# A change to a kernel

A Trainium2 kernel in raw Bass for eight cores. Each change is traced through the code before it is run; then its result is given, and at the end why.

## The inputs

From the reference program:

~~~python
kernel_name = 'mk_seq_preln_d1_jaxref_r8_b2f98b'
_drawn_inputs = setup_inputs
def setup_inputs(seed: int=0):
    np.random.seed(seed)
    _w = jnp.asarray
    def _L0_attn_setup():
        import jax, jax.numpy as jnp
        import numpy as np
        N_HEADS = 32
        ROPE_THETA = 10000.0
        def _rope_cos_sin(sl, head_dim, dtype):
            inv_freq = 1.0 / ROPE_THETA ** (jnp.arange(0, head_dim, 2, dtype=jnp.float32) / head_dim)
            pos = jnp.arange(sl, dtype=jnp.float32)
            freqs = pos[:, None] * inv_freq[None, :]
            emb = jnp.concatenate([freqs, freqs], axis=-1)
            return (jnp.cos(emb).astype(dtype), jnp.sin(emb).astype(dtype))
        def _rotate_half(x):
            h = x.shape[-1] // 2
            return jnp.concatenate([-x[..., h:], x[..., :h]], axis=-1)
        key = jax.random.key(seed)
        ks = jax.random.split(key, 5)
        bs, sl, hs = (2, 256, 512)
        scale = hs ** (-0.5)
        return {'hidden_states': jax.random.normal(ks[0], (bs, sl, hs), jnp.float32), 'wq': jax.random.normal(ks[1], (hs, hs), jnp.float32) * scale, 'wk': jax.random.normal(ks[2], (hs, hs), jnp.float32) * scale, 'wv': jax.random.normal(ks[3], (hs, hs), jnp.float32) * scale, 'wo': jax.random.normal(ks[4], (hs, hs), jnp.float32) * scale}
    _L0_attn_in = _L0_attn_setup()
    def _L0_ffn_setup():
        import jax, jax.numpy as jnp
        import numpy as np
        import math
        B, S, IN, OUT = (4, 256, 512, 512)
        E, R, K = (8, 64, 128)
        SCALE = 64.0 / 64.0
        MULTIPLIER = 1.0
        key = jax.random.key(seed)
        ks = jax.random.split(key, 6)
        return {'x': jax.random.normal(ks[0], (B, S, IN), jnp.float32), 'W_org': jax.random.normal(ks[1], (OUT, IN), jnp.float32) * 0.02, 'lora_down': jax.random.normal(ks[2], (E, IN, R), jnp.float32) * 0.02, 'lora_up': jax.random.normal(ks[3], (E, R, OUT), jnp.float32) * 0.02, 'lora_keys': jax.random.normal(ks[4], (E, K), jnp.float32), 'Wq': jax.random.normal(ks[5], (K, IN), jnp.float32) * 0.02}
    _L0_ffn_in = _L0_ffn_setup()
    _d = {'L0_attn_hidden_states': _L0_attn_in['hidden_states'], 'L0_attn_wq': _L0_attn_in['wq'], 'L0_attn_wk': _L0_attn_in['wk'], 'L0_attn_wv': _L0_attn_in['wv'], 'L0_attn_wo': _L0_attn_in['wo'], 'L0_ffn_W_org': _L0_ffn_in['W_org'], 'L0_ffn_lora_down': _L0_ffn_in['lora_down'], 'L0_ffn_lora_up': _L0_ffn_in['lora_up'], 'L0_ffn_lora_keys': _L0_ffn_in['lora_keys'], 'L0_ffn_Wq': _L0_ffn_in['Wq']}
    _x0 = _d['L0_attn_hidden_states']
    _d['L0_attn_hidden_states'] = jax.random.normal(jax.random.fold_in(jax.random.key(seed), 1), (2, 1024, 512), dtype=_x0.dtype)
    del _x0
    return _d
def setup_inputs(seed=0):
    import zlib
    import numpy as np
    out = dict(_drawn_inputs(seed))
    spreads = {}
    factors = {'L0_ffn_lora_keys': 23.6, 'L0_ffn_Wq': 27.221}
    for name, (base, spread) in spreads.items():
        noise = np.random.default_rng([zlib.crc32(name.encode()), seed]).standard_normal(out[name].shape)
        drawn = base * np.exp(spread * noise) if base else spread * noise
        out[name] = jnp.asarray(drawn.astype(out[name].dtype))
    for name, factor in factors.items():
        out[name] = (out[name] * factor).astype(out[name].dtype)
    return out
~~~

## The kernel

This version passes the check below. Parts that the changes do not touch are left out, as marked.

~~~python
from contextlib import ExitStack
import concourse.bass as bass
from concourse import mybir
ALU = mybir.AluOpType
ACT = mybir.ActivationFunctionType
AX = mybir.AxisListType
F32 = mybir.dt.float32
F32R = mybir.dt.float32r
BF16 = mybir.dt.bfloat16
P = 128
CORES = 8
HEADS = 32
THETA = 10000.0
EPS = 1e-5
EXPERTS, RANK, KEY = 8, 64, 128
EARLY_BLOCKS = {1: [(0, 0)], 2: [(0, 1)], 3: [(1, 0)], 4: [(1, 1)], 9: [(0, 2)], 10: [(1, 2)], 11: [(2, 0), (2, 1)]}
DMA = 16
def wait(eng, sem, value):
    if value > 0:
        eng.wait_ge(sem, value)
class Sizes:
    def __init__(s, seq, dim):
        s.S, s.D = seq, dim
        s.HD = dim // HEADS
        s.HALF = s.HD // 2
        s.DC = dim // P
        s.CT = 512
        s.NC = seq // s.CT
        s.TT = s.CT // P
        s.KT = seq // P
        s.SG = HEADS // 16
# ... lines 32 to 42 stand in the diff
    pe.matmul(out, a_hi, b_lo, start=False, stop=False, **how)
    return pe.matmul(out, a_lo, b_hi, start=False, stop=last, **how)
NEWTON_STEPS = 4
def rsqrt_newton(dve, small, s_step, base, s_sqrt, roots):
# ... lines 47 to 50 left out
    dve.tensor_tensor(t, t, v, ALU.mult).then_inc(s_step, 1)
    dve.wait_ge(s_step, base + 2)
    dve.scalar_tensor_tensor(out=t, in0=t, scalar=0.25, in1=h, op0=ALU.mult, op1=ALU.add).then_inc(s_step, 1)
    dve.wait_ge(s_step, base + 3)
    dve.reciprocal(r, t).then_inc(s_step, 1)
    dve.wait_ge(s_step, base + 4)
# ... lines 57 to 95 stand in the diff
        s.s_neg = sem("neg_steps")
        s.s_rows = [sem(f"neg_rows_loaded{n}") for n in range(z.NC)]
        def tiles(qc):
# ... lines 99 to 116 stand in the diff
            if kind == "turn":
                s.turn_at[g, what] = k
        s.last_tile = {(g, t[0]): k for k, (kind, g, t) in enumerate(s.items) if kind == "tile"}
    def slot(s, g, step):
        lo, hi = s.span[g]
        early = s.LEFT if (g, step) == (0, 0) else 0
        return min(lo + s.SLOTS[step], hi) - early, min(lo + s.SLOTS[step + 1], hi)
    def fill(s, pe, banks, lo, hi):
        z = s.z
        for k in range(lo, hi):
            kind, g, what = s.items[k]
            par, bank = g % 2, banks[k % 3]
# ... lines 129 to 148 stand in the diff
    def take(s, dve, banks, lo, hi):
        z = s.z
        for k in range(lo, hi):
            kind, g, what = s.items[k]
# ... lines 153 to 163 stand in the diff
            else:
                for j in range(heads):
                    scores = bank[:, j * width:(j + 1) * width]
                    ins = dve.tensor_tensor_reduce(out=scores, in0=scores, in1=s.c["causal"][:, z.CT - width:],
                                                   scale=1.0, scalar=-3e38, op0=ALU.add, op1=ALU.max,
                                                   accum_out=to[:, j:j + 1])
                ins.then_inc(s.s_taken, 1)
# ... lines 171 to 183 stand in the diff
        s.all = sb("values", [P, z.NC, z.G, z.TT, z.GH * z.HD], F32)
        s.group = [sb(f"v_group{n}", [P, z.KT, z.GH, 2 * z.HD], F32) for n in range(2)]
        s.s_ones = sem("v_ones_ready")
        s.s_group = sem("v_group_chunk_ready")
    def copy(s, pool, g, chunk):
        z = s.z
# ... lines 190 to 195 stand in the diff
    def __init__(s, nc, z, c, sb, sem):
        s.z, s.c = z, c
        s.LAST = z.G // 2 - 1
        s.raw = sb("out_raw", [P, z.NC, z.CT], F32)
        s.sums = sb("sums", [P, z.GH * z.S // P], F32)
# ... lines 201 to 203 left out
        s.inv_last = sb("last_inverse_sums", [P, z.TT, z.GH], F32)
        s.attn_last = sb("last_attn_turned", [P, z.TT, z.GH, z.HD], F32)
        s.hi = sb("attn_hi", [P, z.DC, z.S], F32R)
        s.lo = sb("attn_lo", [P, z.DC, z.S], F32R)
# ... lines 208 to 218 left out
        s.s_rows = sem("last_attn_turned_back")
# ... lines 220 to 223 left out
    def rows_out(s, sp, g):
        sp.wait_ge(s.s_raw, s.z.NC * (g + 1))
        sp.dma_start(s.bounce[g].rearrange("h r t -> (h r) t"),
                     s.raw[:, :, :].rearrange("p c t -> p (c t)")).then_inc(s.s_bounce, DMA)
    def rows_in(s, sp, g):
        z, half = s.z, 64 * (g % 2)
        sp.wait_ge(s.s_bounce, DMA * (g + 1))
        wait(sp, s.s_back, DMA * g)
        sp.dma_start(s.sums[:, :], s.bounce[g][:, z.HD].rearrange("h (x y) -> h x y", x=P // z.GH)).then_inc(s.s_sums, DMA)
        wait(sp, s.s_div, g // 2)
        sp.dma_start(s.num[half:half + 64, :], s.bounce[g][:, 0:z.HD]).then_inc(s.s_num, DMA)
# ... lines 235 to 240 left out
    def inverse_in(s, sp, g):
        z, half = s.z, 64 * (g % 2)
# ... lines 243 to 268 left out
    def turn_last(s, pe, chunk, bank):
        z = s.z
        pe.wait_ge(s.s_raw, z.NC * (z.G - 1) + chunk + 1)
        for t in range(z.TT):
            mm = pe.transpose(bank[:, t * P:(t + 1) * P], s.raw[:, chunk, t * P:(t + 1) * P], s.c["ident"][:, :])
        mm.then_inc(s.s_turned, 1)
    def divide_last(s, dve, chunk, bank):
        z = s.z
        rows = bank[:, :].rearrange("p (t h r) -> p t h r", t=z.TT, h=z.GH)
# ... lines 278 to 284 left out
    def turn_back(s, pe, chunk, bank):
        pe.wait_ge(s.s_last, chunk + 1)
        for t in range(s.z.TT):
            mm = pe.matmul(bank[64:, t * P:(t + 1) * P], s.attn_last[:, t].rearrange("p h f -> p (h f)"), s.c["ident"][:, :],
# ... lines 289 to 300 left out
def project_tile(pe, z, c, finish, bank, n, blocks):
    cols = slice(n * P, (n + 1) * P)
    for k in blocks:
        pe.wait_ge(finish.s_lo, k + 1 + (n // z.TT + 1 if k == finish.LAST else 0))
        mm = exact_product(pe, bank, finish.hi[:, k, cols], finish.lo[:, k, cols], c["wo_hi"][:, k], c["wo_lo"][:, k],
                           k == 0, k == finish.LAST, skip_group_check=True)
    return mm
def layer_kernel(nc, z, x, w_in, rope, w_o, w_org, down_t, up, keys_t, wq, out):
    with ExitStack() as keep:
        def sb(name, shape, dt):
            return keep.enter_context(nc.sbuf_tensor(name, shape, dt))
        def sem(name):
            return keep.enter_context(nc.semaphore(name))
        c = {
            "ident": sb("ident", [P, P], F32),
            "ident_b": sb("ident_b", [P, P], BF16),
# ... lines 317 to 321 left out
        stacks = Stacks(nc, z, sb, sem)
        row_max = RowMax(nc, z, c, stacks, sb, sem)
        values = Values(z, sb, sem)
        project_phase(nc, z, c, x, w_in, rope, stacks, row_max, values)
        for name, blocks, width in (("wo", z.DC, z.D), ("down", z.ER, z.D), ("w_org", 1, z.D), ("up", z.ER, P),
                                    ("wq", 1, z.D), ("keys", 1, EXPERTS)):
# ... lines 328 to 333 left out
        singles = [keep.enter_context(nc.psum_tensor(f"bank{n}", [P, z.CT], F32)) for n in range(4, 8)]
        attention_phase(nc, z, c, x, (w_o, down_t, w_org, up, wq, keys_t), stacks, row_max, values, finish, pairs, singles)
        banks = [pair[:, n] for pair in pairs for n in range(2)] + [bank[:, :] for bank in singles]
        ffn_phase(nc, z, c, values, finish, banks, out)
def project_phase(nc, z, c, x, w_in, rope, stacks, row_max, values):
    NU = z.NU
    QKC = 2 * z.D
    with ExitStack() as ctx:
        def sb(name, shape, dt):
# ... lines 343 to 353 stand in the diff
        xlo = sb("xlo", [P, z.NC, z.DC, z.CT], F32R)
# ... lines 355 to 361 stand in the diff
        pt = ctx.enter_context(nc.psum_tensor("pt", [P, 2, z.DC, P], F32))
        pu = ctx.enter_context(nc.psum_tensor("pu", [P, 2, 2, z.CT], F32))
        pv = ctx.enter_context(nc.psum_tensor("pv", [P, z.D], F32))
        spare = ctx.enter_context(nc.psum_tensor("spare_bank", [P, z.CT], F32))
# ... lines 366 to 368 left out
        s_wlo = [sem(f"wlo_ready{n}") for n in range(3)]
# ... lines 370 to 373 left out
        s_xn = sem("xn_ready")
        s_tr = sem("transposed")
        s_xhi = sem("xhi_ready")
        s_xlo = sem("xlo_ready")
        s_unit = sem("unit_projected")
        s_v = sem("v_projected")
# ... lines 380 to 396 stand in the diff
        MAX_CUTS = [lo + (hi - lo) * n // CUTS for n in range(CUTS + 1)]
        block = ctx.enter_context(nc.Block())
        def late_slot(n):
# ... lines 400 to 403 left out
        def _(sp):
            def load_x(i):
                wait(sp, s_xn, z.TT * i)
                for t in range(z.TT):
                    row = i * z.CT + t * P
                    sp.dma_start(xin[:, t, :], x[row:row + P, :]).then_inc(s_x[t], DMA)
            def store_parts(i, p):
# ... lines 411 to 427 stand in the diff
                for k in range(z.DC):
                    sp.dma_start(wraw[k][:, cols], w_in[k * P:(k + 1) * P, cols]).then_inc(s_wraw[n], DMA)
                if n < z.NC:
                    sp.dma_start(table[:, n], rope[n]).then_inc(s_table[n], DMA)
            load_x(1)
            for p in range(NU - 1):
# ... lines 434 to 436 left out
            store_parts(0, NU - 1)
            store_parts(1, 0)
            store_parts(1, 1)
            for g in range(2):
                load_first_stacks(g, 1)
# ... lines 442 to 455 stand in the diff
            return buf[:, i, :, t * P:(t + 1) * P]
        @block.gpsimd
        def _(pool):
            pool.memset(c["ident"][:, :], 0.0).then_inc(s_setup, 1)
            pool.memset(c["ident_b"][:, :], 0.0).then_inc(s_setup, 1)
            pool.memset(c["causal"][:, :], 0.0).then_inc(s_setup, 1)
            pool.wait_ge(s_setup, 3)
            for m in (c["ident"], c["ident_b"]):
                pool.affine_select(out=m[:, :], in_=m[:, :], compare_op=ALU.not_equal, fill=1.0, base=0,
                                   pattern=[[-1, P]], channel_multiplier=1).then_inc(c["s_const"], 1)
            pool.affine_select(out=c["causal"][:, z.CT - P:], in_=c["causal"][:, z.CT - P:], compare_op=ALU.is_ge, fill=-3e38,
                               base=0, pattern=[[-1, P]], channel_multiplier=1).then_inc(c["s_const"], 1)
            def rotate(i):
                for u in range(NU):
# ... lines 470 to 476 stand in the diff
                    pool.tensor_tensor(ro[:, 1], pr[:, 2], pr[:, 3], ALU.add).then_inc(s_rot, 1)
                    if n:
                        rest_of(n - 1)
# ... lines 480 to 507 stand in the diff
        @block.scalar
        def _(act):
# ... lines 510 to 512 left out
            def upper(i, t):
                act.wait_ge(s_tr, z.TT * i + t + 1)
# ... lines 515 to 529 stand in the diff
            def whole_hi(n, blocks=range(z.DC)):
                act.wait_ge(s_wraw[n], DMA * z.DC)
                for k in blocks:
                    act.copy(whi[:, k, SECTIONS[n]], wraw[k][:, SECTIONS[n]]).then_inc(s_whi, 1)
# ... lines 534 to 542 left out
            for i in range(z.NC):
                for p in range(NU):
                    if i == 1 and p:
                        store_v(AFTER_UNIT[p - 1][0])
                    if i == 0 and p in (1, 2):
# ... lines 548 to 557 stand in the diff
                    row_max.load_rows(act, 0, 0)
        @block.vector
        def _(dve):
            def ln_stats(i):
                base = LN_STEPS * i
                for t in range(z.TT):
                    dve.wait_ge(s_x[t], DMA * (i + 1))
                    ins = dve.bn_stats(stats[:, t, :], xin[:, t, :])
# ... lines 566 to 572 left out
            def ln_apply(i):
                rsqrt_newton(dve, [small[:, n] for n in range(4)], s_ln, LN_STEPS * i + 3, s_sqrt, i + 1)
                wait(dve, s_tr, z.TT * i)
                for t in range(z.TT):
                    dve.tensor_scalar(xn[:, t, :], xin[:, t, :], mv[:, t, 0:1], small[:, 3, t:t + 1],
                                      ALU.subtract, ALU.mult).then_inc(s_xn, 1)
            def lower(i, t):
                dve.wait_ge(s_xhi, z.TT * i + t + 1)
                dve.tensor_tensor(x_tile(xlo, i, t), turned(i, t), x_tile(xhi, i, t).bitcast(F32),
                                  ALU.subtract).then_inc(s_xlo, 1)
            def products(i, u, half):
                n = NU * i + u
                a, b = pu[:, u % 2, 0, :], pu[:, u % 2, 1, :]
                if half == 0:
                    dve.wait_ge(s_unit, n + 1)
                    wait(dve, s_rot, 2 * n - 2)
                    dve.tensor_tensor(prod[:, u % 2, 0], a, table[:, i, 0], ALU.mult)
                    dve.tensor_tensor(prod[:, u % 2, 1], b, table[:, i, 1], ALU.mult).then_inc(s_prod, 1)
                else:
                    dve.tensor_tensor(prod[:, u % 2, 2], b, table[:, i, 0], ALU.mult)
                    dve.tensor_tensor(prod[:, u % 2, 3], a, table[:, i, 1], ALU.mult).then_inc(s_prod, 1)
            def units(i, first=0):
                dve.wait_ge(s_table[i], DMA)
                for u in range(first, NU):
# ... lines 597 to 599 left out
                        lower(1, 2 * u - 2)
                        lower(1, 2 * u - 1)
# ... lines 602 to 613 stand in the diff
                lower(0, t)
            ln_stats(1)
            dve.wait_ge(s_table[0], DMA)
# ... lines 617 to 621 left out
            row_max.take(dve, max_banks, MAX_CUTS[0], MAX_CUTS[-1])
        @block.tensor
        def _(pe):
            pe.wait_ge(c["s_const"], 3)
            def transpose(i, t):
                pe.wait_ge(s_xn, z.TT * i + t + 1)
                wait(pe, s_xlo, i * (z.TT + t - 1))
                for k in range(z.DC):
                    mm = pe.transpose(turned(i, t)[:, k, :], xn[:, t, k * P:(k + 1) * P], c["ident"][:, :])
                mm.then_inc(s_tr, 1)
            def first_half_unit(out, col):
# ... lines 633 to 635 left out
                for k in range(z.DC):
                    pe.wait_ge(s_wlo[0], k + 1)
                    pe.matmul(out, wlo[:, k, col], xhi[:, 0, k], start=False, stop=False)
                pe.wait_ge(s_xlo, z.TT)
                for k in range(z.DC):
                    mm = pe.matmul(out, whi[:, k, col], xlo[:, 0, k], start=False, stop=(k == z.DC - 1))
                return mm
            def unit(i, p):
                n, u = NU * i + p, ORDER[i][p]
                wait(pe, s_prod, 2 * n - 2)
                for half in range(2):
                    col = slice(u * 2 * P + half * P, u * 2 * P + (half + 1) * P)
                    if n == 0 and half == 0:
                        mm = first_half_unit(pu[:, 0, 0, :], col)
                        continue
                    for k in range(z.DC):
                        if i == 0 and half == 0 and u % z.SG == 0:
                            pe.wait_ge(s_wlo[u // z.SG], k + 1)
                        mm = exact_product(pe, pu[:, p % 2, half, :], whi[:, k, col], wlo[:, k, col],
                                           xhi[:, i, k], xlo[:, i, k], k == 0, k == z.DC - 1)
                mm.then_inc(s_unit, 1)
            def project_v(n, k):
# ... lines 658 to 664 left out
                mm = exact_product(pe, v_bank(n), x_tile(xhi, i, t)[:, k], x_tile(xlo, i, t)[:, k],
# ... lines 666 to 668 left out
            def fill_maxima(lo, hi):
                for k in range(lo, hi):
                    kind, _, what = row_max.items[k]
# ... lines 672 to 695 left out
def attention_phase(nc, z, c, x, weights, stacks, row_max, values, finish, st, singles):
    STEPS = [(qc, kb) for qc in range(z.NC) for kb in range(z.TT * (qc + 1))]
# ... lines 698 to 702 left out
    def q0(step):
        qc, kb = STEPS[step]
        return max(0, kb - z.TT * qc) * P
    with ExitStack() as ctx:
        def sb(name, shape, dt):
            return ctx.enter_context(nc.sbuf_tensor(name, shape, dt))
        def sem(name):
            return ctx.enter_context(nc.semaphore(name))
        qs, ks = stacks.q, stacks.k
# ... lines 712 to 726 left out
        def evacuate(eng, copy, g, qc):
            eng.wait_ge(s_pv, NS * g + (z.TT if qc == 0 else NS))
            wait(eng, finish.s_bounce, DMA * g)
            copy(finish.raw[:, qc, :], po[:, :]).then_inc(finish.s_raw, 1)
        @block.sync
        def _(sp):
            def load_stacks(g, tc):
                last_reader = NS - 1 if tc else NS - 1 - z.TT
                wait(sp, s_qk, 2 * (NS * (g - 2) + last_reader + 1))
                stacks.load(sp, g, tc)
            def load_residual():
                sp.wait_ge(values.s_group, z.NC * z.G)
                sp.dma_start(values.residual(), x.rearrange("(t p) d -> p t d", p=P)).then_inc(c["s_residual"], DMA)
            for g in range(z.G):
                if 0 < g < z.G - 1:
                    load_stacks(g + 1, 1)
                if g > 0:
                    finish.rows_out(sp, g - 1)
                    finish.rows_in(sp, g - 1)
# ... lines 746 to 752 stand in the diff
                    finish.inverse_out(sp, g - 1)
                    finish.inverse_in(sp, g - 1)
            load_residual()
        @block.gpsimd
        def _(pool):
            def mask(g, step):
                pool.wait_ge(s_exp, 2 * (NS * g + step) + 2)
                t = probs[step % RING][:, :, 0:P]
                pool.affine_select(out=t, in_=t, compare_op=ALU.is_ge, fill=0.0, base=0,
                                   pattern=[[0, z.GH], [1, P]], channel_multiplier=-1).then_inc(s_mask, 1)
            def split_rest(name, k):
                pool.wait_ge(s_hi, pieces.index((name, k)) + 1)
                pool.tensor_tensor(c[name + "_lo"][:, k], c[name][:, k], c[name + "_hi"][:, k].bitcast(F32),
                                   ALU.subtract).then_inc(s_lo, 1)
            for g in range(z.G):
                pair = (g - 3) // 2
                for step in range(NS):
                    if step in MASKED:
                        mask(g, step)
                    if step == 3 and g + 1 < z.G:
                        wait(pool, s_pv, NS * g)
# ... lines 774 to 783 left out
        def _(act):
            def exps(g, step, pair):
                n = NS * g + step
                w = z.CT - q0(step)
                wait(act, s_pv, n - RING + 1)
                act.wait_ge(s_qk, 2 * n + pair + 1)
                act.activation(probs[step % RING][:, 2 * pair:2 * pair + 2, 0:w], st[pair][:, :, 0:w],
                               ACT.Exp, scale=z.HD ** -0.5).then_inc(s_exp, 1)
            for g in range(z.G):
                pair = (g - 3) // 2
                for step in range(NS):
# ... lines 795 to 806 left out
                    if step == 3 and g in SPLIT:
                        act.wait_ge(c["s_weights"], DMA * len(WEIGHTS))
                        for name, k in SPLIT[g]:
                            act.copy(c[name + "_hi"][:, k], c[name][:, k]).then_inc(s_hi, 1)
            evacuate(act, act.copy, z.G - 1, 1)
        @block.vector
        def _(dve):
# ... lines 814 to 831 left out
        def _(pe):
            def scores(g, step, pair):
# ... lines 834 to 845 stand in the diff
                qc, kb = STEPS[step]
                pe.wait_ge(s_exp, 2 * n + 2)
                if step in MASKED:
                    pe.wait_ge(s_mask, len(MASKED) * g + MASKED.index(step) + 1)
                if kb == 0:
                    wait(pe, finish.s_raw, z.NC * g + qc)
                    if qc == 0:
                        pe.wait_ge(values.s_group, z.NC * (g + 1))
                for h in range(z.GH):
                    mm = pe.matmul(po[32 * h:32 * h + 32, q0(step):], vg[g % 2][:, kb, h, :],
                                   probs[step % RING][:, h, 0:z.CT - q0(step)],
                                   start=(kb == 0), stop=(kb == z.TT * (qc + 1) - 1))
                mm.then_inc(s_pv, 1)
            def fill_up(step):
# ... lines 860 to 863 left out
                for n, k in EARLY_BLOCKS.get(step, ()):
                    if k == 0:
                        pe.wait_ge(row_max.s_taken, len(row_max.items))
                        if early[n] is turned:
# ... lines 868 to 878 stand in the diff
                    row_max.fill(pe, max_banks, lo, a)
                    scores(g, step, 1)
                    row_max.fill(pe, max_banks, a, d)
# ... lines 882 to 885 left out
                    row_max.fill(pe, max_banks, d, hi)
                    if g == z.G - 1:
# ... lines 888 to 890 left out
def ffn_phase(nc, z, c, values, finish, bank, out):
    ER = z.ER
    NT = z.KT
    BT = z.TT
# ... lines 895 to 897 left out
    with ExitStack() as ctx:
        def sb(name, shape, dt):
            return ctx.enter_context(nc.sbuf_tensor(name, shape, dt))
        def sem(name):
            return ctx.enter_context(nc.semaphore(name))
# ... lines 903 to 908 left out
        xn, ot, w_t = c["wo"], c["down"][:, 0:z.NC, :], c["down"][:, z.NC, :]
# ... lines 910 to 921 left out
        py = [bank[n] for n in (7, 5, 6, 4, 2, 3, 0, 1)]
# ... lines 923 to 929 left out
        s_ones = sem("ones_set")
# ... lines 931 to 934 left out
        s_xn = sem("xn2_ready")
        s_tr = sem("transposed2")
# ... lines 937 to 948 left out
        s_wlo = sem("w_ffn_lo_ready")
# ... lines 950 to 1097 left out
        def _(pe):
# ... lines 1099 to 1103 left out
            def transpose(n):
                pe.wait_ge(s_xn, n + 1)
                wait(pe, s_xlo, n - BT + 1)
                for k in range(z.DC):
                    mm = pe.transpose(turns[n % BT][:, k, :], xn[:, n % BT, k * P:(k + 1) * P], c["ident"][:, :])
                mm.then_inc(s_tr, 1)
# ... lines 1110 to 1112 left out
                pe.matmul(pout[chunk][:, at:at + P], row_tile(n)[:, 0:P], c["ident"][:, :],
                          start=(at == 0), stop=False, skip_group_check=True)
# ... lines 1115 to 1132 left out
            for n in range(LATE, NT):
                pe.wait_ge(s_xn, n + 1)
                for k in range(z.DC):
                    mm = pe.matmul(psum[:, k:k + 1], xn[:, n % BT, k * P:(k + 1) * P], ones_column,
# ... lines 1137 to 1140 left out
            for k in range(z.DC):
                mm = pe.matmul(scores, total[:, k:k + 1], gate_w[:, k], start=(k == 0), stop=(k == z.DC - 1))
# ... lines 1143 to 1148 left out
            for r in range(ER):
                pe.wait_ge(s_ulo, r + 1)
                mm = exact_product(pe, pd, up_hi[:, r], up_lo[:, r], down[0][:, r], down[1][:, r], r == 0, r == ER - 1)
# ... lines 1152 to 1156 left out
            for chunk, cols in enumerate(HALVES):
                for k in range(z.DC):
                    if chunk == 0:
                        pe.wait_ge(s_wlo, k + 1)
                    mm = exact_product(pe, pout[chunk], wf_hi[:, k], wf_lo[:, k], xt_hi[:, k, cols], xt_lo[:, k, cols],
                                       False, k == z.DC - 1, skip_group_check=True)
                mm.then_inc(s_final, 1)
def _rotation_tables(z):
# ... lines 1165 to 1168 left out
    rows = np.tile(np.repeat(both.transpose(2, 0, 1), z.GH, axis=0), (4, 1, 1))
    return np.ascontiguousarray(rows.reshape(P, 2, z.NC, z.CT).transpose(2, 0, 1, 3))
def kernel(L0_attn_hidden_states, L0_attn_wq, L0_attn_wk, L0_attn_wv, L0_attn_wo, L0_ffn_W_org,
# ... lines 1172 to 1182 left out
    def core_arrays(core):
        batch, block = divmod(core, per_batch)
        order = np.roll(np.arange(dim), -block * P)
        own = order[:P]
        xb = x[batch][:, order]
        w_q, w_k, w_v = (np.asarray(w)[order] for w in (L0_attn_wq, L0_attn_wk, L0_attn_wv))
        arrays = {
# ... lines 1190 to 1193 left out
            "w_org": np.asarray(L0_ffn_W_org)[own][:, order],
            "down_t": np.asarray(L0_ffn_lora_down).transpose(0, 2, 1).reshape(EXPERTS * RANK, dim)[:, order],
            "up": np.asarray(L0_ffn_lora_up).reshape(EXPERTS * RANK, dim)[:, own],
            "keys_t": np.asarray(L0_ffn_lora_keys).T,
            "wq": np.asarray(L0_ffn_Wq)[:, order],
# ... lines 1199 to 1205 stand in the diff
    result = run_bass_kernel_spmd(nc, in_maps, core_ids=list(range(CORES)))
    columns = [r["y"].T for r in result.results]
    return np.stack([np.concatenate(columns[b * per_batch:(b + 1) * per_batch], axis=1) for b in range(batches)])
~~~

## The check

Each version is built for the chip and then run in the instruction-level simulator with its race detector on. The run must end, and the outputs must be finite and agree with the reference within bounds. A version can fail by a data race, a semaphore race, a deadlock, NaN or inf, wrong values, a read of memory that it has not written, or a refusal by the build. The simulator fills memory that was never written with NaN and refuses most reads of bytes that still belong to an earlier tile.

## Change 1, to the kernel above

~~~diff
--- before.py
+++ after.py
@@ -32,11 +32,11 @@
         s.NU = 2 * s.SG
         s.GH = 4
         s.G = HEADS // s.GH
-        s.ROWS = 6 * s.HD
+        s.ROWS = 3 * s.HD
+        s.PAIRS = s.GH // 2
         s.ER = EXPERTS * RANK // P
-Q_RUNS = [(0, 3), (0, 2), (0, 1)]
-K_PARTS = [(0, 3), (1, 2), (2, 1)]
-STACK_LOADS = len(Q_RUNS) + len(K_PARTS)
+STACK_LOADS = 8
+LANE = 64
 MP = 2
 def exact_product(pe, out, a_hi, a_lo, b_hi, b_lo, first, last, **how):
     pe.matmul(out, a_hi, b_hi, start=first, stop=False, **how)
@@ -57,39 +57,40 @@
 class Stacks:
     def __init__(s, nc, z, sb, sem):
         s.z = z
-        s.q = [sb(f"q_stack{n}", [P, z.NC, z.GH, z.CT], BF16) for n in range(2)]
-        s.k = [sb(f"k_stack{n}", [P, z.NC, z.GH, z.CT], BF16) for n in range(2)]
+        s.q = [sb(f"q_stack{n}", [P, z.NC, z.PAIRS, z.CT], F32R) for n in range(2)]
+        s.k = [sb(f"k_stack{n}", [P, z.NC, z.PAIRS, z.CT], F32R) for n in range(2)]
         s.s_loaded = [[sem(f"stack_loaded{n}_{qc}") for qc in range(z.NC)] for n in range(2)]
         s.s_qk = sem("scores_ready")
         s.s_ones = sem("k_stack_ones_ready")
-        s.parts = {n: nc.dram_tensor(f"{n}_parts", [z.NC * z.G, 3, 2, z.HALF, z.GH, z.CT], BF16,
+        s.parts = {n: nc.dram_tensor(f"{n}_parts", [z.NC * z.G, 2, 2, z.HALF, z.GH, z.CT], F32,
                                      kind="Internal").ap() for n in "qk"}
+    def set_ones(s, pool):
+        z = s.z
+        for n in range(2):
+            for lane in range(2):
+                pool.memset(s.k[n][LANE * lane + 32:LANE * (lane + 1), :, :, :], 1.0).then_inc(s.s_ones, 1)
     def load(s, sp, g, tc):
         z, par = s.z, g % 2
-        own_q, own_k = (s.parts[n][g + tc * z.G].rearrange("s f e h t -> (s f e) (h t)") for n in "qk")
-        row = 0
-        for part, n in Q_RUNS:
-            sp.dma_start(s.q[par][row:row + z.HD * n, tc].rearrange("p h t -> p (h t)"),
-                         own_q[z.HD * part:z.HD * (part + n)]).then_inc(s.s_loaded[par][tc], DMA)
-            row += z.HD * n
-        row = 0
-        for part, times in K_PARTS:
-            src = own_k[z.HD * part:z.HD * (part + 1)].rearrange("(a p) t -> a p t", a=1)
-            sp.dma_start(s.k[par][row:row + z.HD * times, tc].rearrange("p h t -> p (h t)"),
-                         src.broadcast_to([times, z.HD, z.GH * z.CT])).then_inc(s.s_loaded[par][tc], DMA)
-            row += z.HD * times
+        done = s.s_loaded[par][tc]
+        for lane in range(2):
+            own_q, own_k = (s.parts[n][g + tc * z.G].rearrange("s f e (p z) t -> z (s f e) p t", z=2)[lane] for n in "qk")
+            q, k = (t[par][LANE * lane:LANE * lane + z.ROWS, tc].bitcast(F32) for t in (s.q, s.k))
+            sp.dma_start(q[0:2 * z.HD], own_q).then_inc(done, DMA)
+            sp.dma_start(q[2 * z.HD:], own_q[0:z.HD]).then_inc(done, DMA)
+            sp.dma_start(k[0:z.HD], own_k[0:z.HD]).then_inc(done, DMA)
+            sp.dma_start(k[z.HD:], own_k).then_inc(done, DMA)
     def loaded(s, eng, g, tc):
         eng.wait_ge(s.s_loaded[g % 2][tc], DMA * STACK_LOADS * (g // 2 + 1))
 class RowMax:
-    LEFT = 1
-    SLOTS = [0, 4, 7, 10, 12, 17, 21, 25, 29, 33, 36, 38, 40]
+    LEFT = 2
+    SLOTS = [0, 5, 9, 11, 13, 17, 22, 26, 30, 34, 36, 38, 42]
     def __init__(s, nc, z, c, stacks, sb, sem):
         s.z, s.c, s.stacks = z, c, stacks
         s.ROWS = MP * z.GH * z.TT
-        s.top = sb("row_max", [P, 2, z.NC, z.GH, z.TT], F32)
-        s.top2 = sb("row_max_early_keys", [P, 2, z.GH, z.TT], F32)
-        s.neg = sb("neg_parts", [P, z.NC, MP, z.GH, z.TT], BF16)
-        s.rows = [sb(f"neg_rows{n}", [s.ROWS, P], BF16) for n in range(z.NC)]
+        s.top = sb("row_max", [P, 2, z.NC, 2, z.PAIRS, z.TT], F32)
+        s.top2 = sb("row_max_early_keys", [P, 2, 2, z.PAIRS, z.TT], F32)
+        s.neg = sb("neg_parts", [P, z.NC, 2, MP, z.PAIRS, z.TT], F32)
+        s.rows = [sb(f"neg_rows{n}", [s.ROWS, P], F32R) for n in range(z.NC)]
         s.s_item = sem("max_bank_filled")
         s.s_taken = sem("max_bank_read")
         s.s_comb = sem("max_combined")
@@ -99,18 +100,19 @@
             for qt in range(z.TT):
                 for kc in range(qc + 1):
                     width = z.CT if kc < qc else (qt + 1) * P
-                    n = z.CT // width
-                    for h in range(0, z.GH, n):
-                        yield qc, qt, kc, width, h, min(n, z.GH - h)
+                    n = min(z.CT // width, z.PAIRS)
+                    for pair in range(0, z.PAIRS, n):
+                        for lane in range(2):
+                            yield qc, qt, kc, width, lane, pair, n
         s.items, s.span, s.turn_at = [], {}, {}
         for g in range(-1, z.G):
             own = []
             if g + 1 < z.G:
                 own = [("tile", g + 1, t) for t in tiles(0)]
                 late = [("tile", g + 1, t) for t in tiles(1)]
-                own += late[:5] + [("turn", g + 1, 0)] + late[5:]
+                own += late[:6] + [("turn", g + 1, 0)] + late[6:]
             if g >= 0:
-                own.insert(3, ("turn", g, 1))
+                own.insert(4, ("turn", g, 1))
             s.span[g] = (len(s.items), len(s.items) + len(own))
             s.items += own
         for k, (kind, g, what) in enumerate(s.items):
@@ -129,20 +131,21 @@
             wait(pe, s.s_taken, k - 2)
             if kind == "turn":
                 pe.wait_ge(s.s_neg, MP * (z.NC * g + what + 1))
-                pe.transpose(bank[0:s.ROWS, 0:P // 2].bitcast(BF16), s.neg[:, what].rearrange("p s h t -> p (s h t)"),
-                             s.c["ident_b"][:, :]).then_inc(s.s_item, 1)
+                pe.matmul(bank[0:s.ROWS, 0:P], s.neg[:, what].rearrange("p z s h t -> p (z s h t)"), s.c["ident"][:, :],
+                          start=True, stop=True).then_inc(s.s_item, 1)
                 continue
-            qc, qt, kc, width, h0, heads = what
+            qc, qt, kc, width, lane, pair, heads = what
+            rows = slice(LANE * lane, LANE * lane + z.ROWS)
             for j in range(heads):
-                mm = pe.matmul(bank[:, j * width:(j + 1) * width], s.stacks.q[par][0:z.ROWS, qc, h0 + j, qt * P:(qt + 1) * P],
-                               s.stacks.k[par][0:z.ROWS, kc, h0 + j, 0:width],
+                mm = pe.matmul(bank[:, j * width:(j + 1) * width], s.stacks.q[par][rows, qc, pair + j, qt * P:(qt + 1) * P],
+                               s.stacks.k[par][rows, kc, pair + j, 0:width],
                                start=(j == 0), stop=True, skip_group_check=True)
             mm.then_inc(s.s_item, 1)
     def negate(s, dve, g, qc):
         base = MP * (s.z.NC * g + qc)
-        m = s.top[:, g % 2, qc].rearrange("p h t -> p (h t)")
-        part = [s.neg[:, qc, n].rearrange("p h t -> p (h t)") for n in range(MP)]
-        dve.tensor_scalar(part[0], m, -1.0, None, ALU.mult).then_inc(s.s_neg, 1)
+        m = s.top[:, g % 2, qc].rearrange("p z h t -> p z (h t)")
+        part = [s.neg[:, qc, :, n].rearrange("p z h t -> p z (h t)") for n in range(MP)]
+        dve.tensor_scalar(part[0].bitcast(F32R), m, -1.0, None, ALU.mult).then_inc(s.s_neg, 1)
         dve.wait_ge(s.s_neg, base + 1)
         dve.scalar_tensor_tensor(out=part[1], in0=m, scalar=-1.0, in1=part[0],
                                  op0=ALU.mult, op1=ALU.subtract).then_inc(s.s_neg, 1)
@@ -153,11 +156,11 @@
             par, bank = g % 2, banks[k % 3]
             dve.wait_ge(s.s_item, k + 1)
             if kind == "turn":
-                wait(dve, s.s_rows[what], DMA * g)
-                dve.tensor_copy(s.rows[what][:, :], bank[0:s.ROWS, 0:P // 2].bitcast(BF16)).then_inc(s.s_taken, 1)
+                wait(dve, s.s_rows[what], 2 * DMA * g)
+                dve.tensor_copy(s.rows[what][:, :], bank[0:s.ROWS, 0:P]).then_inc(s.s_taken, 1)
                 continue
-            qc, qt, kc, width, h, heads = what
-            to = (s.top2[:, par] if kc < qc else s.top[:, par, qc])[:, h:h + heads, qt]
+            qc, qt, kc, width, lane, pair, heads = what
+            to = (s.top2[:, par] if kc < qc else s.top[:, par, qc])[:, lane, pair:pair + heads, qt]
             if kc < qc:
                 dve.reduce_max(to, bank[:, 0:heads * width].rearrange("p (h k) -> p h k", h=heads),
                                AX.X).then_inc(s.s_taken, 1)
@@ -171,13 +174,17 @@
             if k == s.last_tile[g, qc]:
                 dve.wait_ge(s.s_taken, k + 1)
                 if qc > 0:
-                    m = s.top[:, par, qc].rearrange("p h t -> p (h t)")
-                    dve.tensor_tensor(m, m, s.top2[:, par].rearrange("p h t -> p (h t)"), ALU.max).then_inc(s.s_comb, 1)
+                    m = s.top[:, par, qc].rearrange("p z h t -> p (z h t)")
+                    dve.tensor_tensor(m, m, s.top2[:, par].rearrange("p z h t -> p (z h t)"), ALU.max).then_inc(s.s_comb, 1)
                     dve.wait_ge(s.s_comb, g + 1)
                 s.negate(dve, g, qc)
     def load_rows(s, act, g, qc):
         act.wait_ge(s.s_taken, s.turn_at[g, qc] + 1)
-        act.dma_start(s.stacks.q[g % 2][s.z.ROWS:s.z.ROWS + MP, qc], s.rows[qc][:, :]).then_inc(s.s_rows[qc], DMA)
+        half = s.ROWS // 2
+        for lane in range(2):
+            at = LANE * lane + s.z.ROWS
+            act.dma_start(s.stacks.q[g % 2][at:at + MP, qc].bitcast(F32),
+                          s.rows[qc][half * lane:half * (lane + 1), :].bitcast(F32)).then_inc(s.s_rows[qc], DMA)
 class Values:
     def __init__(s, z, sb, sem):
         s.z = z
@@ -190,6 +197,8 @@
         to = s.group[g % 2][:, chunk * z.TT:(chunk + 1) * z.TT, :, 0:z.HD]
         pool.tensor_copy(to.rearrange("p t h f -> p (t h) f"),
                          s.all[:, chunk, g].rearrange("p t (h f) -> p (t h) f", f=z.HD)).then_inc(s.s_group, 1)
+    def scratch(s):
+        return [s.all[:, n].rearrange("p g t f -> p (g t f)").rearrange("p (t d) -> p t d", t=s.z.TT) for n in range(2)]
     def residual(s):
         return s.all[:, :, :, :, :].rearrange("p c g t f -> p (c g t f)").rearrange("p (n d) -> p n d", n=s.z.KT)
 class Finish:
@@ -343,11 +352,10 @@
             return ctx.enter_context(nc.sbuf_tensor(name, shape, dt))
         def sem(name):
             return ctx.enter_context(nc.semaphore(name))
-        xin = stacks.q[0][:, :, :, :].rearrange("p c h t -> p (c h t)").bitcast(F32).rearrange("p (t d) -> p t d", t=z.TT)
-        xn = stacks.k[0][:, :, :, :].rearrange("p c h t -> p (c h t)").bitcast(F32).rearrange("p (t d) -> p t d", t=z.TT)
+        xin, xn = values.scratch()
         wraw = [sb(f"w_in{k}", [P, 3 * z.D], F32) for k in range(z.DC)]
-        parts = [sb(f"parts{n}", [P, 3, 2, z.CT], BF16) for n in range(2)]
-        parts.append(wraw[1][:, :].bitcast(BF16).rearrange("p (n e t) -> p n e t", n=3, e=2))
+        parts = [[sb(f"parts{n}_{half}", [P, 2, z.CT], F32R)[:, :, :] for half in ("hi", "lo")] for n in range(2)]
+        parts.append([wraw[n][:, 0:2 * z.CT].bitcast(F32R).rearrange("p (e t) -> p e t", e=2) for n in range(2)])
         whi = sb("whi", [P, z.DC, 3 * z.D], F32R)
         wlo = sb("wlo", [P, z.DC, 3 * z.D], F32R)
         xhi = sb("xhi", [P, z.NC, z.DC, z.CT], F32R)
@@ -355,7 +363,6 @@
         table = sb("table", [P, z.NC, 2, z.CT], F32)
         prod = sb("prod", [P, 2, 4, z.CT], F32)
         rot = sb("rot", [P, 2, 2, z.CT], F32)
-        rest = wraw[0][:, 0:2 * z.CT].rearrange("p (e t) -> p e t", e=2)
         stats = sb("stats", [P, z.TT, 6], F32)
         mv = sb("mv", [P, z.TT, 2], F32)
         small = sb("small", [P, 4, z.TT], F32)
@@ -380,17 +387,14 @@
         s_vout = sem("v_stored")
         s_prod = sem("products_ready")
         s_rot = sem("rotated")
-        s_p1 = sem("part1_ready")
-        s_rest = sem("rest_ready")
-        s_p2 = sem("part2_ready")
-        s_p3 = sem("part3_ready")
+        s_p1 = sem("upper_parts_ready")
+        s_p2 = sem("lower_parts_ready")
         s_put = [sem(f"parts_stored{n}") for n in range(3)]
         s_setup = sem("pool_setup")
         LN_STEPS = 3 + NEWTON_STEPS
-        POOL_PART3 = NU * z.NC - 2
         SECTIONS = [slice(n * z.D, (n + 1) * z.D) for n in range(3)]
         ORDER = [(0, 1, 2, 3), (0, 2, 1, 3)]
-        AFTER_UNIT = [(0, (0, 0)), (1, (0, 0)), (2, (0, 5)), (3, (5, 11))]
+        AFTER_UNIT = [(0, (0, 0)), (1, (0, 0)), (2, (0, 6)), (3, (6, 12))]
         LATE = list(range(z.TT, z.KT))
         CUTS = len(LATE) * z.DC
         lo, hi = AFTER_UNIT[-1][1][1], row_max.span[-1][1] - row_max.LEFT
@@ -411,17 +415,16 @@
                 n, u = NU * i + p, ORDER[i][p]
                 to = stacks.parts["qk"[u // z.SG]]
                 g = i * z.G + u % z.SG * z.GH
-                for part, ready in enumerate((s_p1, s_p2, s_p3)):
+                for part, ready in enumerate((s_p1, s_p2)):
                     sp.wait_ge(ready, n + 1)
                     for half in range(2):
                         dst = to[g:g + z.GH, part, half].rearrange("g e h t -> g (e h) t")
-                        sp.dma_start(dst, parts[n % 3][:, part, half, :]).then_inc(s_put[n % 3], DMA)
+                        sp.dma_start(dst, parts[n % 3][part][:, half, :].bitcast(F32)).then_inc(s_put[n % 3], DMA)
             def load_first_stacks(g, tc):
-                sp.wait_ge(s_xn, z.KT)
-                sp.wait_ge(s_tr, z.KT)
+                sp.wait_ge(stacks.s_ones, 4)
                 first = [NU * tc + p for p in range(NU) if ORDER[tc][p] % z.SG == 0]
                 for n in first:
-                    sp.wait_ge(s_put[n % 3], 6 * DMA * (n // 3 + 1))
+                    sp.wait_ge(s_put[n % 3], 4 * DMA * (n // 3 + 1))
                 stacks.load(sp, g, tc)
             load_x(0)
             for n, cols in enumerate(SECTIONS):
@@ -442,14 +445,11 @@
             store_parts(1, 2)
             store_parts(1, 3)
             for n in range(NU * z.NC - 3, NU * z.NC):
-                sp.wait_ge(s_put[n % 3], 6 * DMA * (n // 3 + 1))
+                sp.wait_ge(s_put[n % 3], 4 * DMA * (n // 3 + 1))
         def split_rest(eng, n, k):
             cols = SECTIONS[n]
             eng.wait_ge(s_whi, n * z.DC + k + 1)
             eng.tensor_tensor(wlo[:, k, cols], wraw[k][:, cols], whi[:, k, cols].bitcast(F32), ALU.subtract).then_inc(s_wlo[n], 1)
-        def part3(eng, n):
-            eng.wait_ge(s_p2, n + 1)
-            eng.tensor_tensor(parts[n % 3][:, 2], rest[:, :, :], parts[n % 3][:, 1], ALU.subtract).then_inc(s_p3, 1)
         def turned(i, t):
             return pu[:, 1, t - 2].rearrange("p (k t) -> p k t", k=z.DC) if i == 0 and t > 1 else pt[:, t % 2]
         def x_tile(buf, i, t):
@@ -470,7 +470,7 @@
                     n = NU * i + u
                     pr, ro = prod[:, u % 2], rot[:, u % 2]
                     wait(pool, s_p1, n - 1)
-                    wait(pool, s_rest, n - 1)
+                    wait(pool, s_p2, n - 1)
                     pool.wait_ge(s_prod, 2 * n + 1)
                     pool.tensor_tensor(ro[:, 0], pr[:, 0], pr[:, 1], ALU.subtract).then_inc(s_rot, 1)
                     pool.wait_ge(s_prod, 2 * n + 2)
@@ -480,28 +480,16 @@
                 if i == z.NC - 1:
                     rest_of(NU * z.NC - 1)
             def rest_of(n):
-                if n == 0:
-                    for section in range(2):
-                        pool.wait_ge(s_wlo[section], z.DC)
-                wait(pool, s_p3, n)
                 pool.wait_ge(s_p1, n + 1)
-                pool.tensor_tensor(rest[:, :, :], rot[:, n % 2], parts[n % 3][:, 0], ALU.subtract).then_inc(s_rest, 1)
-                if n >= POOL_PART3:
-                    part3(pool, n)
+                pool.tensor_tensor(parts[n % 3][1], rot[:, n % 2], parts[n % 3][0].bitcast(F32), ALU.subtract).then_inc(s_p2, 1)
             for n in range(2):
                 for k in range(z.DC):
                     split_rest(pool, n, k)
             for n in range(2):
                 pool.memset(values.group[n][:, :, :, z.HD:], 1.0).then_inc(values.s_ones, 1)
-            pool.wait_ge(values.s_ones, 2)
-            pool.memset(stacks.k[1][z.ROWS:, :, :, :], 1.0).then_inc(stacks.s_ones, 1)
-            pool.wait_ge(stacks.s_ones, 1)
+            stacks.set_ones(pool)
             rotate(0)
             rotate(1)
-            pool.wait_ge(s_tr, z.KT)
-            pool.wait_ge(s_p3, NU * z.NC)
-            pool.memset(stacks.k[0][z.ROWS:, :, :, :], 1.0).then_inc(stacks.s_ones, 1)
-            pool.wait_ge(stacks.s_ones, 2)
             for chunk in range(z.NC):
                 pool.wait_ge(s_vout, z.TT * (chunk + 1))
                 values.copy(pool, 0, chunk)
@@ -515,15 +503,12 @@
                 act.copy(x_tile(xhi, i, t), turned(i, t)).then_inc(s_xhi, 1)
             def part1(i, u):
                 n = NU * i + u
-                wait(act, s_put[n % 3], 6 * DMA * (n // 3))
+                wait(act, s_put[n % 3], 4 * DMA * (n // 3))
                 if n == 2:
                     for section in range(3):
                         act.wait_ge(s_wlo[section], z.DC)
                 act.wait_ge(s_rot, 2 * n + 2)
-                act.copy(parts[n % 3][:, 0], rot[:, n % 2]).then_inc(s_p1, 1)
-            def part2(i, u):
-                act.wait_ge(s_rest, NU * i + u + 1)
-                act.copy(parts[(NU * i + u) % 3][:, 1], rest[:, :, :]).then_inc(s_p2, 1)
+                act.copy(parts[n % 3][0], rot[:, n % 2]).then_inc(s_p1, 1)
             def store_v(n):
                 act.wait_ge(s_v, n + 1)
                 act.copy(values.all[:, n // z.TT, :, n % z.TT, :], v_bank(n).rearrange("p (g f) -> p g f", g=z.G)).then_inc(s_vout, 1)
@@ -548,10 +533,7 @@
                         upper(1, 2 * p - 2)
                         upper(1, 2 * p - 1)
                     part1(i, p)
-                    if i or p:
-                        part2(i, p - 1)
             store_v(AFTER_UNIT[-1][0])
-            part2(z.NC - 1, NU - 1)
             for n in LATE:
                 store_v(n)
                 if n == LATE[-2]:
@@ -602,12 +584,8 @@
                     if (i, u) == (0, 1):
                         for k in range(z.DC):
                             split_rest(dve, 2, k)
-                    if (i or u > 1) and (i, u) != (1, 3):
-                        part3(dve, NU * i + u - 2)
                     if i == 1:
                         row_max.take(dve, max_banks, *AFTER_UNIT[u][1])
-                    if i == 1 and u == 2:
-                        part3(dve, NU + 1)
             ln_stats(0)
             ln_apply(0)
             for t in range(z.TT):
@@ -746,7 +724,7 @@
                 if g + 2 < z.G:
                     load_stacks(g + 2, 0)
                 if g == 0:
-                    sp.wait_ge(row_max.s_rows[1], DMA)
+                    sp.wait_ge(row_max.s_rows[1], 2 * DMA)
                     for name, src in zip(WEIGHTS, weights):
                         sp.dma_start(c[name][:, :, :], src.rearrange("(a p) n -> p a n", p=P)).then_inc(c["s_weights"], DMA)
                 if g > 0:
@@ -834,12 +812,13 @@
                 n = NS * g + step
                 qc, kb = STEPS[step]
                 if kb == 0 and pair == 0:
-                    pe.wait_ge(row_max.s_rows[qc], DMA * (g + 1))
+                    pe.wait_ge(row_max.s_rows[qc], 2 * DMA * (g + 1))
                 wait(pe, s_exp, 2 * n + pair - 1)
-                for h in (2 * pair, 2 * pair + 1):
-                    mm = pe.matmul(st[pair][:, h % 2, 0:z.CT - q0(step)],
-                                   ks[g % 2][0:z.ROWS + MP, kb // z.TT, h, kb % z.TT * P:(kb % z.TT + 1) * P],
-                                   qs[g % 2][0:z.ROWS + MP, qc, h, q0(step):], start=True, stop=True)
+                for lane in range(2):
+                    rows = slice(LANE * lane, LANE * lane + z.ROWS + MP)
+                    mm = pe.matmul(st[pair][:, lane, 0:z.CT - q0(step)],
+                                   ks[g % 2][rows, kb // z.TT, pair, kb % z.TT * P:(kb % z.TT + 1) * P],
+                                   qs[g % 2][rows, qc, pair, q0(step):], start=True, stop=True)
                 mm.then_inc(s_qk, 1)
             def weigh(g, step):
                 n = NS * g + step
@@ -868,11 +847,12 @@
                             pe.wait_ge(finish.s_lo, finish.LAST + 2)
                     project_tile(pe, z, c, finish, early[n][:, :], n, [k])
             pe.wait_ge(values.s_ones, 2)
-            pe.wait_ge(stacks.s_ones, 2)
+            pe.wait_ge(stacks.s_ones, 4)
             for g in range(z.G):
                 for step in range(NS):
                     lo, hi = row_max.slot(g, step)
-                    a, d = lo + (hi - lo + 3) // 4, hi - (hi - lo) // 4
+                    a = min(lo + 2, hi)
+                    d = max(a, hi - (hi - lo - 2) // 2 + (hi - lo) % 2) if hi - lo > 4 else hi
                     if g + 1 < z.G and step in (0, z.TT):
                         stacks.loaded(pe, g + 1, step // z.TT)
                     scores(g, step, 0)
@@ -1199,7 +1179,7 @@
         }
         return {"in_" + n: np.ascontiguousarray(a) for n, a in arrays.items()}
     in_maps = [core_arrays(core) for core in range(CORES)]
-    nc = bacc.Bacc("TRN2", target_bir_lowering=False, num_devices=CORES)
+    nc = bacc.Bacc("TRN2", target_bir_lowering=False, num_devices=CORES, dynamic_dma_scratch_size=1024)
     args = [nc.dram_tensor(n, a.shape, mybir.dt.from_np(a.dtype), kind="ExternalInput").ap() for n, a in in_maps[0].items()]
     args.append(nc.dram_tensor("y", [P, seq], F32, kind="ExternalOutput").ap())
     layer_kernel(nc, z, *args)
~~~

### Trace

1. The diff, in order.
   - Sizes: ROWS 96→48, PAIRS=2, STACK_LOADS 6→8, LANE=64.
   - Stacks: q/k become F32R [128,2,2,512]; `set_ones` is added; DRAM parts become F32 with two parts; eight DMAs per load.
   - RowMax: LEFT, SLOTS, lane-split top/neg/rows, a matmul turn, two DMAs per `load_rows`.
   - Values: `scratch()` now hosts xin and xn.
   - project_phase: hi/lo parts, parts[2] in wraw[0] and wraw[1]; rest and part3 go; s_put counts 6→4; AFTER_UNIT changes.
   - attention_phase: `s_rows` counts double, scores run per lane, s_ones is 4, fill cuts change.
   - Bacc: `dynamic_dma_scratch_size=1024`.

2. Constants: HD=16, HALF=8, NC=2, TT=4, GH=4, G=8, SG=2, NU=4, NS=12. Stack bytes were 2·4·512·2=8192 and are now 2·2·512·4=8192. `parts` grow from 12288 to 16384 B, neg by 128 B and the two rows tiles by 512 B in total. Growth is 4736 B, while the smaller scratch asks for less reserved space. The Trainium skill ("SBUF") puts a 16 KiB descriptor carveout there for SWDGE; the printed DMAs issue from sp and act. The total cannot be formed.

3. Is the stack layout right? Source `"s f e (p z) t -> z (s f e) p t"` indexed `[lane]` is [32,2,512], head h=2p+z. q rows: 0-31 hi,lo; 32-47 hi. k rows: 0-15 hi; 16-47 hi,lo. The products are hi·hi, lo·hi, hi·lo, three useful terms over 48 rows. The target `q[0:32]` in lane 0 is partitions 0-31 and in lane 1 is 64-95. Eight DMAs give 128 per load, matching `DMA * STACK_LOADS * (g // 2 + 1)`.

4. Who writes rows 48-49? `memset(s.k[n][LANE * lane + 32:LANE * (lane + 1)...], 1.0)` covers 32-63 and 96-127, with four increments. Loads overwrite 32-47 only after `sp.wait_ge(stacks.s_ones, 4)`; rows 48,49 stay 1.0. PE waits for 4 before its 50-row scores. On q, `load_rows` writes at 48 and 112, two rows each. Rows 50-63 of q are never read, since the slice ends at 50. All bytes read have a writer.

5. Neg layout: [P,2,2(z),2(s),2(h),4(t)], flattened to 32 columns. The turn computes neg.T @ ident into [32,128], both operands F32. Lane z takes rows 16z..16z+15 in order (s h t), 2048 values, against [2,2,512], also 2048, in the same order. `s_rows` gains 32 per group; waits are 32g before overwriting rows, 32(g+1) before scores, and 32 for sp. They agree.

6. Row tiles: lane 0 runs at rows 0-49 and lane 1 at 64-113. The Trainium skill ("PSUM") says different row tiles may not write one bank together. Scores write `st[pair][:, lane, ...]`, [P,2,512] F32, one bank per lane. In `fill`, each item holds one lane and one of three banks, and reuse of a bank waits `s_taken` k-2, so item k-3 has been read. Two heads in one item share a lane; the second has start False onto bits that the first cleared, so it overwrites disjoint columns. No bank clash.

7. Item counts. tiles(0): widths 128 and 256 give 2 each, 384 and 512 give 4 each: 12. tiles(1): 16 early-key items plus 12: 28. span[-1]=41, spans 0..6 are 42 each, matching SLOTS' last entry 42, and span[7]=1. Turn (g,1) is at index 4, in step 0 (0..5), before scores step 4 needs `s_rows[1]`. Index 13 is the first chunk-1 tile; step 4 starts at 13 and `stacks.loaded(pe, g + 1, 1)` is called at step 4. Turn (g+1,0) is index 19, in step 5 (17..22); formerly index 17, in step 5 (17..21). So act's load step, left out, sees it in the same step as before.

8. Cuts. At g=0 step 0, lo=39 and hi=46: a=41, d=max(41,46-2+1)=45. A middle slot of 5 gives a=lo+2, d=hi-1+1=hi. For g=7, one item gives a=d=hi, then empty ranges. Every item is filled once. Item 45 is turn (0,1), needing s_neg 4; item 40 is the last tile and precedes it, so the DVE can take and negate it. No cycle appears in the printed lines; DVE's order around take is left out.

9. xin and xn now lie in values.all chunks 0 and 1. Can act's `store_v(0)` overwrite live xin? It runs at i=1, p=1. At i=0, p=1,2 act runs `upper(1, ...)`, the last waiting s_tr≥8; PE's transposes waited s_xn up to 8, and those increments complete the reads of xin. The same s_tr≥8 ends PE's reads of xn before chunk 1 is written. load_x(1) still waits s_xn≥4. Closed by the s_tr chain.

10. Removed part3/rest. Pool writes rot[n%2] after s_p1≥n-1 and s_p2≥n-1, so both readers of n-2 are done. `rest_of(n)` waits s_p1≥n+1, which follows act's s_rot≥2n+2, so rot is complete. The lo buffer's earlier store is covered by act's s_put≥64·(n//3) wait before that s_p1. For n=2, act waits all three s_wlo before wraw[0] is reused; pool's write to wraw[1] follows s_p1≥3 and inherits it. Stores issue four DMAs per unit.
    Final s_put values: n=5 →128, n=6 →192, n=7 →192. For load_first_stacks(…,1), n=4 and 5 need 128 on s_put[1] and s_put[2]. Those increments are reachable, since store_parts(1,1) was issued before.

11. The old s_xn/s_tr waits in load_first_stacks guarded the xin/xn alias in stacks; that alias is gone. The removed `pool.wait_ge(values.s_ones, 2)` precedes an independent memset, and PE still waits values.s_ones.

12. Could `load_rows` overwrite q rows still read by group g-2? The turn for g is issued by PE after the scores of g-2, and the Trainium skill ("TensorE: Matmul & The Clock Gate") says matmuls finish in program order. DVE waits on s_item, and act on s_taken. Ordered.

13. Operands: DMAs of F32R data use `.bitcast(F32)` on the F32R side, so no cast is asked of sp or act. Hi and lo are rounded by act and pool before DRAM; rows are rounded by the DVE copy. `part[0]` is rounded through bitcast and `part[1]` takes the residue, so the shift stays accurate. Memset partitions start at 32 and 96; matmul rows start at 0 and 64. Whether the builder objects to an F32R memset or to F32 DMA feeding F32R matmuls is not stated by the Trainium skill.

14. Weighing: no printed line breaks an order, a count or a shape. The riskiest new access is xin/xn inside values.all, closed by act's s_tr≥8 wait before `store_v(0)`. What remains is builder acceptance of the F32R stacks and the unseen space sum. The forecast is a pass.

Verdict before the run: it passes the check (chance of passing: 80 in 100).

### Result

The version was refused by the build.

~~~text
AssertionError: memset: ap has dtype dt.float32r, which MEMSET cannot write (the compiler back end fails NEFF generation with NCC_IXCG864, an ISA check); memset a float32 bitcast of the access pattern instead, ap.bitcast(dt.float32), which fills it with the constant's float32 bits (a float32r matmul truncates the low 12 mantissa bits of whatever the tile holds)
  line 334, in layer_kernel: project_phase(nc, z, c, x, w_in, rope, stacks, row_max, values)
  line 457, in project_phase: @block.gpsimd
  line 490, in _: stacks.set_ones(pool)
  line 71, in set_ones: pool.memset(s.k[n][LANE * lane + 32:LANE * (lane + 1), :, :, :], 1.0).then_inc(s.s_ones, 1)
~~~

## Trying a fix

The message rejects the output of a `memset` whose access pattern has dtype float32r. Its inner line is the `pool.memset` in `set_ones`, called from the Pool block of `project_phase`. Change 1 allocates `s.k` as F32R where it was BF16, and the new `set_ones` passes its slice uncast. Step 13 of the trace left this builder question open. A repair has to give the instruction a float32 view of the same bytes and keep all four increments. The constant 1.0 has zeros in its low 12 mantissa bits, so the truncation named by the message leaves it exact. The other printed memsets write `ident`, `ident_b`, `causal` and `values.group`; the change leaves them alone. The DMAs of stacks, parts and rows already use `.bitcast(F32)`, so only this line needs mending.

~~~diff
--- before.py
+++ after.py
@@ -69,5 +69,5 @@
         for n in range(2):
             for lane in range(2):
-                pool.memset(s.k[n][LANE * lane + 32:LANE * (lane + 1), :, :, :], 1.0).then_inc(s.s_ones, 1)
+                pool.memset(s.k[n][LANE * lane + 32:LANE * (lane + 1), :, :, :].bitcast(F32), 1.0).then_inc(s.s_ones, 1)
     def load(s, sp, g, tc):
         z, par = s.z, g % 2
~~~

Each memset now writes float32 over the same 32 partitions, and `s_ones` still reaches 4, so loads and scores keep their order. The cast keeps the element size and adds no space. The first build stopped while the Pool block was traced, so later blocks, the space total and the simulated order of the new F32R stacks are still untried. The trace found those counts and shapes consistent, which favours a pass. Chance of passing: 82 in 100.

The patched version failed with a data race.

~~~text
RaceCondition: Serialization hazard (Pool instruction with Q7 core 2 writing SBUF partitions 32-47 then Pool instruction with Q7 core 0 writing SBUF partitions 32-47): the earlier instruction is Pool instruction #21 and engine Pool is only synchronized with Pool instructions through #11 when the current instruction issues; two Q7 cores both reading, or both writing, the same 16 SBUF partitions at the same time can corrupt data and hang the Pool engine (seen on trn2 hardware). Make the Pool engine wait for the earlier instruction's completion before it issues the current one.
Earlier instruction:
I-202 :  PL Memset out=[dt.float32@v_group1_set+16:[[1024, 128], [32, 32], [1, 16]]] mode=Const constant=1065353216  update:S[v_ones_ready]++1
Current instruction:
[cut]
~~~

### A second try, on top of the first

The float32r refusal is gone; a race it hid now shows. The earlier instruction is the `v_group1` Memset, #21; its start partition is 0, so core 2 writes 32-47. The current instruction is cut, but the first memset of `set_ones` starts at 32, so its core 0 writes 32-47. Pool is synchronized only through #11. The change removed `pool.wait_ge(values.s_ones, 2)`, wrongly passed by step 11 as preceding an independent memset. The same slip follows: the wait on `stacks.s_ones` after the old memset also went. `rotate(0)` writes `rot` from partition 0, with cores 2 and 6 on 32-47 and 96-111, while core 0 may still be there. Waits on both sides of `set_ones` are needed. Its own memsets start at 32 and 96 and give each partition group the same core every time, so none is needed between them.

~~~diff
--- before.py
+++ after.py
@@ -488,5 +488,7 @@
             for n in range(2):
                 pool.memset(values.group[n][:, :, :, z.HD:], 1.0).then_inc(values.s_ones, 1)
+            pool.wait_ge(values.s_ones, 2)
             stacks.set_ones(pool)
+            pool.wait_ge(stacks.s_ones, 4)
             rotate(0)
             rotate(1)
~~~

The first wait completes both group memsets before the 32-partition start shifts the cores; the second completes all four stack memsets before `rotate(0)` shifts them back. Pool itself issues every counted increment earlier, so neither wait can deadlock. Later printed Pool operands all start at partition 0. The kernel now builds, so the space total fits. Races further on, in the scratch aliases or left-out lines, and the values remain the risk. Chance of passing: 86 in 100.

The patched version passed the check.

The run confirms that this version builds and passes the check; it was not run on a chip. The patch cures both faults. The first try's "so only this line needs mending" held for the refusal alone: the Pool waits had to be mended as well. The second race was read from the code: no run had only the first wait, so the detector's need for `pool.wait_ge(stacks.s_ones, 4)` is not proven. Pool gives up the overlap of the group memsets, the stack memsets and the start of `rotate(0)`. No other place to mend shows.

## Why change 1 failed

The deciding rule for the refusal comes from the message: MEMSET cannot write float32r. Before the change, `s.k` was `BF16`, a dtype that the build accepted for memsets of its rows from `z.ROWS`.

The second rule: in a Pool compute instruction the Q7 cores are counted from the start partition of the operand, and program order does not hold one core back for another. Where two Pool instructions both read or both write the same 16 partitions through different cores, the later one has to wait for the earlier one. Before the change, `pool.wait_ge(values.s_ones, 2)` and `pool.wait_ge(stacks.s_ones, 1)` stood around the memset of `stacks.k[1]`, which started at partition 96. Later waits on `s_tr` and `s_p3`, and one for `stacks.s_ones` to reach 2, stood around that of `stacks.k[0]`. Different tensors do not make such instructions independent.

On a chip. The build refuses this version, so no program exists and nothing reaches a chip.

The trace in hindsight. Step 13 met the place and left open "Whether the builder objects to an F32R memset". Step 14 then forecast a pass with that operand unresolved. Its "no printed line breaks an order, a count or a shape" is false for the order of the Pool memsets, and its list of what remains leaves that race out. The printed code held a hint, not the rule: the same diff bitcasts the float32r side of its DMAs, and the memset was the one F32R output filled from a constant. The rule itself is in the message.

Step 4 credited the four memsets as writers of rows 48 and 49 without settling their dtype.

Step 11 called the removed `pool.wait_ge(values.s_ones, 2)` harmless because it "precedes an independent memset". The first try's run showed the race that this allowed. The step looked at tensors and not at start partitions, and did not examine the removed wait on `stacks.s_ones` before `rotate(0)`. The patched version has a wait on each side of `set_ones`; only the need for the one in front was shown by a run.

Step 2's growth rightly leaves out `top` and `top2`, whose sizes do not change, and its sum, 4096+128+512=4736 bytes, recounts.

To carry over. When a change turns a tile's dtype into float32r, check every memset that fills it: the message shows that MEMSET cannot write float32r, and it offers a float32 bitcast of the output instead. When it removes a wait between Pool instructions, or gives one of them a new start partition, compare their start partitions as well as their tensors.
